# A change to a kernel

A Trainium2 kernel in Tile for eight cores. Each change is traced through the code before it is run; then its result is given, and at the end why.

## The inputs

From the reference program:

~~~python
kernel_name = 'mk_prb_d1_jaxref_r8_00089e'
~~~

The reference program's inputs, by name, type and shape, before any split over the cores:

~~~text
L0_attn_hidden_states: bfloat16 [4, 1024, 256]
L0_attn_W_in: bfloat16 [256, 4640]
L0_attn_b_in: bfloat16 [4640]
L0_attn_conv_w: bfloat16 [2560, 4]
L0_attn_conv_b: bfloat16 [2560]
L0_attn_A_log: bfloat16 [32]
L0_attn_D_param: bfloat16 [32]
L0_attn_dt_bias: bfloat16 [32]
L0_attn_norm_w: bfloat16 [2048]
L0_attn_W_out: bfloat16 [2048, 256]
L0_attn_b_out: bfloat16 [256]
L0_attn_mup_vector: bfloat16 [4640]
L0_ffn_W_router: bfloat16 [8, 256]
L0_ffn_W_sgate: bfloat16 [1, 256]
L0_ffn_Ws_gate_up: bfloat16 [256, 1408]
L0_ffn_Ws_down: bfloat16 [704, 256]
L0_ffn_We_gate_up: bfloat16 [8, 256, 352]
L0_ffn_We_down: bfloat16 [8, 176, 256]
~~~

## The kernel

This version passes the check below. Parts that the changes do not touch are left out, as marked.

~~~python
import ml_dtypes
import numpy as np
from concourse import bass, mybir
from concourse.libnrt import (
    PhysicalAddress,
    get_dma_mask_from_physical,
    logical_to_physical_core_id,
)
ACT = mybir.ActivationFunctionType
OP = mybir.AluOpType
BF = mybir.dt.bfloat16
F32 = mybir.dt.float32
AX = mybir.AxisListType
NT = 4
T = 512
NJ = 20
NH = 32
NF = 17
BIG = 30000.0
LN88 = 4.4773368
K_SEG = 117
def input_shard_spec():
    return {"L0_attn_hidden_states": (("core_a", "core_b"), None, None)}
def _consts():
    p = np.arange(128)
    ident = np.eye(128, dtype=np.float32)
    same = (p[:, None] // 64) == (p[None, :] // 64)
    upto = (same & (p[:, None] <= p[None, :])).astype(np.float32)
    after = (same & (p[:, None] > p[None, :])).astype(np.float32)
    ind = [np.repeat((p // 64 == c).astype(np.float32)[:, None], 128, 1) for c in (0, 1)]
    mean = np.zeros((128, 8, 8), np.float32)
    rows = np.zeros((128, 8, 128), np.float32)
    for gi in range(8):
        mean[:, gi, gi] = 1.0 / 256
        rows[gi, gi, :] = 1.0
    mean, rows = mean.reshape(128, 64), rows.reshape(128, 1024)
    ones = np.ones((128, 128), np.float32)
    id32 = (p[:, None] % 32 == np.arange(32)[None, :]).astype(np.float32)
    eye64 = (p[:, None] % 64 == np.arange(64)[None, :]).astype(np.float32)
# ... lines 40 to 42 left out
    for sp in range(3):
        for c in range(2):
            vc[:, 111 + sp * 2 + c] = (p // 64) == c
    small = np.concatenate([ident, upto, after, ind[0], ind[1], ones, id32, eye64, vc, mean, rows], 1)
    r = np.zeros((128, 1024), np.float32)
    col = np.arange(1024)
    for sp in range(3):
        for h in range(16):
            r[sp * 16 + h] = (col // 64) == h
# ... lines 52 to 54 left out
def _peer(arm, rank):
    base = arm.logical - arm.logical % 8
    pa = PhysicalAddress.from_phys(
        logical_to_physical_core_id(base + rank, arm.node_id_4), node_id=arm.node_id_4
    )
    return pa, get_dma_mask_from_physical(arm.pa.phys, pa.phys)
def kernel(tc, ins, outs):
    nc = tc.nc
    ins = {k: t[tuple(slice(None) for _ in t.shape)] for k, t in ins.items()}
    out = outs[0][:, :, :]
    x_in = ins["L0_attn_hidden_states"]
    w_in = ins["L0_attn_W_in"]
# ... lines 67 to 73 left out
    def open_pool(**kw):
        cm = kw.pop("kind")(**kw)
        pool = cm.__enter__()
# ... lines 77 to 79 left out
    wk = open_pool(kind=tc.sbuf_pool, name="wk", bufs=2)
# ... lines 81 to 83 left out
    dr = open_pool(kind=tc.tile_pool, name="dr", bufs=1, space=bass.MemoryType.DRAM)
    def S(shape, dt, name, tag=None):
        return sb.tile(shape, dt, name=name, tag=tag or name)
    def PB(name, dt=F32, shape=(128, 512)):
        return mmp.tile(list(shape), dt, name=name, tag="mm")
    def BIGP(name):
        return big.tile([128, 4, 512], F32, name=name, tag="big")
# ... lines 91 to 93 left out
    x_sb = S([128, NT, 256], BF, "x_sb")
    nc.sync.dma_start(
        out=x_sb[:], in_=x_in[0, bass.ds(half * T, T), :].rearrange("(i p) d -> p i d", p=128)
    )
    xh = S([3, 256], BF, "xh")
    nc.scalar.dma_start(out=xh[:], in_=x_in[0, 509:512, :])
    par = S([128, 1], F32, "par")
    nc.sync.dma_start(out=par[:], in_=par_dram[bass.ds(half, 1), :].rearrange("a p -> p a"))
    cst = S([128, small_np.shape[1]], BF, "cst")
    nc.scalar.dma_start(out=cst[:], in_=small_dram[:, :])
    ident = cst[:, 0:128]
    upto = cst[:, 128:256]
    after = cst[:, 256:384]
    ind = [cst[:, 384:512], cst[:, 512:640]]
    ones = cst[:, 640:768]
    id32 = cst[:, 768:800]
    eye64 = cst[:, 800:864]
    vconst = cst[:, 864:992]
# ... lines 112 to 118 stand in the diff
    nc.scalar.dma_start(out=vr[0:36, :], in_=ins["L0_attn_b_in"][0:4608].rearrange("(j p) -> j p", p=128))
    nc.scalar.dma_start(out=vr[36:72, :], in_=ins["L0_attn_mup_vector"][0:4608].rearrange("(j p) -> j p", p=128))
    nc.scalar.dma_start(out=vr[72:88, :], in_=ins["L0_attn_norm_w"].rearrange("(j p) -> j p", p=128))
    cw = S([NJ, 512], BF, "cw")
    nc.scalar.dma_start(out=cw[:], in_=ins["L0_attn_conv_w"].rearrange("(j p) k -> j (p k)", p=128))
    cb = S([128, NJ, 32], BF, "cb")
    cbv = ins["L0_attn_conv_b"].rearrange("(j r q) -> r j q", r=4, q=32)
    for r in range(4):
        nc.scalar.dma_start(out=cb[32 * r : 32 * r + 1, :, :], in_=cbv[r : r + 1, :, :])
    for q in range(4):
        nc.sync.dma_start(
            out=winx[:, :, q * 512 : q * 512 + 512], in_=wv[:, :, 2048 + q * 512 : 2560 + q * 512]
        )
    hv = S([128, 5, 32], BF, "hv")
    for n, ap in enumerate(
        (
            ins["L0_attn_b_in"][4608:4640],
            ins["L0_attn_mup_vector"][4608:4640],
            ins["L0_attn_dt_bias"],
            ins["L0_attn_A_log"],
            ins["L0_attn_D_param"],
        )
    ):
        nc.scalar.dma_start(out=hv[:, n, :], in_=ap.partition_broadcast(128))
    wr = S([9, 256], BF, "wr")
    nc.scalar.dma_start(out=wr[0:8, :], in_=ins["L0_ffn_W_router"][:, :])
    nc.scalar.dma_start(out=wr[8:9, :], in_=ins["L0_ffn_W_sgate"][:, :])
    bo = S([128, 256], BF, "bo")
    nc.scalar.dma_start(out=bo[:], in_=ins["L0_attn_b_out"].partition_broadcast(128))
    wgu = S([128, 2, 2, 2112], BF, "wgu", "B")
    wg, wu = wgu[:, 0], wgu[:, 1]
    we = ins["L0_ffn_We_gate_up"]
    wsv = ins["L0_ffn_Ws_gate_up"]
    for k in range(2):
        ks = slice(k * 128, (k + 1) * 128)
        for dst, c0, s0 in ((wg, 0, 0), (wu, 176, 704)):
            nc.sync.dma_start(
                out=dst[:, k, 0:1408].rearrange("p (e c) -> p e c", e=8),
                in_=we[:, ks, c0 : c0 + 176].rearrange("e p c -> p e c"),
            )
            nc.sync.dma_start(out=dst[:, k, 1408:2112], in_=wsv[ks, s0 : s0 + 704])
    wd = S([128, NF, 256], BF, "wd")
    nc.sync.dma_start(
        out=wd[:, 0:11, :], in_=ins["L0_ffn_We_down"].flatten_outer_dims().rearrange("(j p) d -> p j d", p=128)
    )
    nc.sync.dma_start(
        out=wd[:, 11:16, :], in_=ins["L0_ffn_Ws_down"][0:640, :].rearrange("(j p) d -> p j d", p=128)
    )
    nc.sync.dma_start(out=wd[0:64, 16, :], in_=ins["L0_ffn_Ws_down"][640:704, :])
    for q in range(2):
        nc.sync.dma_start(out=winz[:, :, q * 1024 : (q + 1) * 1024], in_=wv[:, :, q * 1024 : (q + 1) * 1024])
    rrs = [S([128, 2, 1024], BF, "rr%d" % n) for n in range(2)]
# ... lines 171 to 216 stand in the diff
        pe.transpose(tw[:, k, :], cwk[:, k, :], ident[0:NJ, 0:NJ])
    wconv = S([128, NJ, 4], F32, "wconv")
    v.tensor_tensor(
        wconv[:].rearrange("p j k -> p k j"), tw[:], mup[:, 16:36].unsqueeze(1).broadcast_to([128, 4, NJ]), OP.mult
# ... lines 221 to 238 stand in the diff
            pe.matmul(
                dps[:, i, :],
                xnT[:, k, i * 128 : (i + 1) * 128],
                winx[:, k, 2560:2592],
# ... lines 243 to 275 stand in the diff
            pe.matmul(
                sums[:, m, :],
                mat,
                las[:, n].rearrange("p i h -> p (i h)"),
                start=(n == 0),
                stop=(n == 2),
# ... lines 282 to 340 stand in the diff
        for src in (xnT, xnTl):
            for k in range(2):
                pe.matmul(
                    rps[:, i, :],
                    src[:, k, i * 128 : (i + 1) * 128],
                    wrT[:, k, 0:9],
# ... lines 347 to 356 left out
    v.tensor_tensor(ex[:, :, 0:8], lg[:, :, 0:8], mx[:, :, 0:1].broadcast_to([128, NT, 8]), OP.subtract)
    v.tensor_scalar(ex[:, :, 8:9], lg[:, :, 8:9], -1.0, 80.0, OP.mult, OP.min)
    a.activation(ex[:], ex[:], ACT.Exp)
    sm = S([128, NT, 2], F32, "sm")
    v.tensor_reduce(sm[:, :, 0:1], ex[:, :, 0:8], AX.X, OP.add)
    v.tensor_scalar(sm[:, :, 1:2], ex[:, :, 8:9], 1.0, None, OP.add)
    v.reciprocal(sm[:], sm[:])
    cwt = S([128, NT, 10], BF, "cwt")
    msk = S([128, NT, 8], F32, "msk")
    v.tensor_tensor(msk[:], lg[:, :, 0:8], mx[:, :, 1:2].broadcast_to([128, NT, 8]), OP.is_ge)
# ... lines 367 to 372 stand in the diff
    cwT = S([9, NT, 128], BF, "cwT")
    v.tensor_copy(cwT[:], cwp[:])
    scr2 = dr.tile([9, T], BF, name="scr2")
    nc.sync.dma_start(out=scr2[:], in_=cwT[:].rearrange("e i t -> e (i t)"))
    def gate_rows(j):
        t = cbp_pool.tile([128, T], BF, name="cbc", tag="cbc")
        q = j * 128
        end = min(q + 128, 2112)
        while q < end:
            e = min(q // 176, 8)
            nxt = end if e == 8 else min(end, (e + 1) * 176)
            nc.sync.dma_start(
                out=t[q - j * 128 : nxt - j * 128, :], in_=scr2[e, :].partition_broadcast(nxt - q)
# ... lines 386 to 478 stand in the diff
            x_tok[:, i, 16:18, :].rearrange("p j (g s) -> p (j g) s", g=4).unsqueeze(2).broadcast_to([128, 8, 4, 32]),
            wdec[:, i].rearrange("p (g r) -> p g r", r=4).unsqueeze(3).broadcast_to([128, 8, 4, 32]),
            OP.mult,
        )
        sp = [PB("sp0"), PB("sp1")]
        for gi in range(8):
            for r in range(4):
                h = gi * 4 + r
                for c in range(2):
                    pe.matmul(
                        sp[c][32 * r : 32 * r + 32, gi * 64 : gi * 64 + 64],
                        bw[64 * c : 64 * c + 64, gi, r, :],
                        x_tok[64 * c : 64 * c + 64, i, h // 2, (h % 2) * 64 : (h % 2) * 64 + 64],
# ... lines 492 to 499 stand in the diff
            t0 = i * 128 + c * 64
            for gh in range(2):
                for r in range(4):
                    rs = slice(32 * r, 32 * r + 32)
                    col = (i * 2 + gh) * 64
                    pe.matmul(
                        cbp[64 * c : 64 * c + 64, r, col : col + 64],
                        bc_ch[rs, gh, t0 : t0 + 64],
                        bc_ch[rs, 2 + gh, t0 : t0 + 64],
                        start=True,
                        stop=True,
                    )
    cbm = S([128, NT, 2, 4, 64], BF, "cbm")
    for i in range(NT):
        v.tensor_copy(
# ... lines 515 to 563 stand in the diff
            pe.matmul(
# ... lines 565 to 689 stand in the diff
~~~

## The check

Each version is built for the chip and then run in the instruction-level simulator with its race detector on. The run must end, and the outputs must be finite and agree with the reference within bounds. A version can fail by a data race, a semaphore race, a deadlock, NaN or inf, wrong values, a read of memory that it has not written, or a refusal by the build. The simulator fills memory that was never written with NaN and refuses most reads of bytes that still belong to an earlier tile. Tile gives a tile its slot at its first write; tiles of one tag take their slots in the order in which the code first writes them, while other ready work may be reordered; a deadlock over slots is found when the kernel is built.

## Change 1, to the kernel above

~~~diff
--- before.py
+++ after.py
@@ -112,7 +112,7 @@
     mean = cst[:, 992:1056].rearrange("p (a b) -> p a b", a=8)
     rows = cst[0:8, 1056:2080].rearrange("p (a b) -> p a b", a=8)
     winx = S([128, 2, 2592], BF, "winx", "D")
-    winz = S([128, 2, 2048], BF, "winz")
+    winz = S([128, 2, 2048], BF, "winz", "Z")
     wv = w_in.rearrange("(k p) c -> p k c", p=128)
     nc.sync.dma_start(out=winx[:, :, 2048:2592], in_=wv[:, :, 4096:4640])
     vr = S([88, 128], BF, "vr")
@@ -171,46 +171,41 @@
     for n in range(2):
         for hf in range(2):
             nc.sync.dma_start(out=rrs[n][:, hf, :], in_=r_dram[:, :])
-    mhalf = S([128, 128], F32, "mhalf")
-    g.memset(mhalf[:], -0.5)
-    def norm_rows(dst_hi, dst_lo, src, np_, nm):
-        st = wk.tile([np_, 6], F32, name="st" + nm, tag="st" + nm)
-        mv = wk.tile([np_, 2], F32, name="mv" + nm, tag="mv" + nm)
-        xn = wk.tile([np_, 256], F32, name="xn" + nm, tag="xn" + nm)
-        v.bn_stats(st[:], src)
-        v.bn_aggr(mv[:], st[:])
-        v.tensor_scalar(mv[:, 1:2], mv[:, 1:2], 1e-5, None, OP.add)
-        g.tensor_tensor(mv[:, 1:2], mv[:, 1:2], mhalf[0:np_, 0:1], OP.pow)
-        v.tensor_scalar(xn[:], src, mv[:, 0:1], mv[:, 1:2], OP.subtract, OP.mult)
-        v.tensor_copy(dst_hi, xn[:])
-        if dst_lo is not None:
-            v.tensor_sub(dst_lo, xn[:], dst_hi)
+    mv = S([128, 5, 2], F32, "mv")
+    g.memset(mv[:], 1.0)
+    eps = S([128, 1], F32, "eps")
+    g.memset(eps[:], 1e-5)
+    rstd = S([128, 5], F32, "rstd")
+    xnh = S([3, 256], BF, "xnh")
     xn_b = wk.tile([128, 2, NT, 256], BF, name="xn_b", tag="gt")
     xn_hi, xn_lo = xn_b[:, 0], xn_b[:, 1]
     xnT = S([128, 2, T], BF, "xnT")
     xnTl = wk.tile([128, 2, T], BF, name="xnTl", tag="rb")
-    xnh = S([3, 256], BF, "xnh")
     xnTh = S([128, 2, 4], BF, "xnTh")
-    for i in range(NT):
-        norm_rows(xn_hi[:, i, :], xn_lo[:, i, :], x_sb[:, i, :], 128, "a")
-    norm_rows(xnh[:], None, xh[:], 3, "h")
-    tp = PB("tp_hi", BF, (128, 2, T))
-    for k in range(2):
-        for i in range(NT):
-            pe.transpose(tp[:, k, i * 128 : (i + 1) * 128], xn_hi[:, i, k * 128 : (k + 1) * 128], ident)
-    v.tensor_copy(xnT[:], tp[:])
-    tph = PB("tp_h", BF, (128, 2, 4))
-    for k in range(2):
-        pe.transpose(tph[:, k, 0:3], xnh[:, k * 128 : (k + 1) * 128], ident[0:3, 0:3])
-    v.tensor_copy(xnTh[:, :, 0:3], tph[:, :, 0:3])
+    srcs = [x_sb[:, i, :] for i in range(NT)] + [xh[:]]
+    for i, src in enumerate(srcs):
+        n = src.shape[0]
+        st = wk.tile([n, 6], F32, name="bst", tag="bst%d" % n)
+        v.bn_stats(st[:], src)
+        v.bn_aggr(mv[0:n, i, :], st[:])
+    a.activation(rstd[:], mv[:, :, 1], ACT.Sqrt, bias=eps[:, 0:1])
+    v.reciprocal(rstd[:], rstd[:])
+    for i in range(NT):
+        v.tensor_scalar(xn_hi[:, i, :], x_sb[:, i, :], mv[:, i, 0:1], rstd[:, i : i + 1], OP.subtract, OP.mult)
+    v.tensor_scalar(xnh[:], xh[:], mv[0:3, 4, 0:1], rstd[0:3, 4:5], OP.subtract, OP.mult)
+    xf = wk.tile([128, NT, 256], F32, name="xf", tag="sq")
+    for i in range(NT):
+        g.tensor_scalar(xf[:, i, :], x_sb[:, i, :], mv[:, i, 0:1], rstd[:, i : i + 1], OP.subtract, OP.mult)
+    g.tensor_tensor(xn_lo, xf[:], xn_hi, OP.subtract)
+    order_eng = {mybir.EngineType.PE, mybir.EngineType.Activation}
+    man = tc.manual_schedule(engines=order_eng)
+    man.__enter__()
     vecs = S([128, 88], F32, "vecs")
     tv = PB("tv", BF, (128, 88))
     pe.transpose(tv[:], vr[:], ident[0:88, 0:88])
     v.tensor_copy(vecs[:], tv[:])
-    b_c = lambda j: vecs[:, j : j + 1]
     mup = vecs[:, 36:72]
-    bz = S([128, 16], F32, "bz")
-    v.tensor_mul(bz[:], vecs[:, 0:16], mup[:, 0:16])
+    bx = vecs[:, 16:36]
     tw = PB("tw", BF, (128, 4, NJ))
     cwk = cw[:].rearrange("j (p k) -> j k p", k=4)
     for k in range(4):
@@ -221,18 +216,42 @@
     )
     diag = S([128, NJ * 4, 32], BF, "diag", "C")
     wcf = wconv[:].rearrange("p j k -> p (j k)")
-    for c0 in (0, 40):
-        v.tensor_tensor(
-            diag[:, c0 : c0 + 40, :],
-            id32.unsqueeze(1).broadcast_to([128, 40, 32]),
-            wcf[:, c0 : c0 + 40].unsqueeze(2).broadcast_to([128, 40, 32]),
+    for eng, c0, c1 in ((v, 64, 80), (g, 0, 32), (g, 32, 64)):
+        eng.tensor_tensor(
+            diag[:, c0:c1, :],
+            id32.unsqueeze(1).broadcast_to([128, c1 - c0, 32]),
+            wcf[:, c0:c1].unsqueeze(2).broadcast_to([128, c1 - c0, 32]),
             OP.mult,
         )
+    tp = PB("tp_hi", BF, (128, 2, T))
+    for i in range(NT):
+        for k in range(2):
+            pe.transpose(tp[:, k, i * 128 : (i + 1) * 128], xn_hi[:, i, k * 128 : (k + 1) * 128], ident)
+    v.tensor_copy(xnT[:, 0, :], tp[:, 0, :])
+    a.copy(xnT[:, 1, :], tp[:, 1, :])
+    tph = PB("tp_h", BF, (128, 2, 4))
+    for k in range(2):
+        pe.transpose(tph[:, k, 0:3], xnh[:, k * 128 : (k + 1) * 128], ident[0:3, 0:3])
+    v.tensor_copy(xnTh[:, :, 0:3], tph[:, :, 0:3])
     twr = PB("twr", BF, (128, 2, 10))
     for k in range(2):
         pe.transpose(twr[:, k, 0:9], wr[:, k * 128 : (k + 1) * 128], ident[0:9, 0:9])
     wrT = S([128, 2, 10], BF, "wrT")
     v.tensor_copy(wrT[:, :, 0:9], twr[:, :, 0:9])
+    bz = S([128, 16], F32, "bz")
+    v.tensor_mul(bz[:], vecs[:, 0:16], mup[:, 0:16])
+    xp = S([128, NJ, 516], BF, "xp", "A")
+    x_tok = S([128, NT, NJ, 128], BF, "x_tok")
+    def in_proj(j, on_act):
+        ps = PB("inx")
+        for k in range(2):
+            pe.matmul(ps[:], winx[:, k, j * 128 : (j + 1) * 128], xnT[:, k, :], start=(k == 0), stop=(k == 1))
+        if on_act:
+            a.activation(xp[:, j, 4:516], ps[:], ACT.Identity, bias=bx[:, j : j + 1])
+        else:
+            v.tensor_scalar(xp[:, j, 4:516], ps[:], bx[:, j : j + 1], None, OP.add)
+    for j in (16, 17, 18, 19):
+        in_proj(j, j % 2)
     dps = PB("dps", F32, (128, NT, 32))
     for i in range(NT):
         for k in range(2):
@@ -243,33 +262,52 @@
                 start=(k == 0),
                 stop=(k == 1),
             )
-    hb = S([128, 2, 32], F32, "hb")
-    v.tensor_tensor(hb[:, 0, :], hv[:, 0, :], hv[:, 1, :], OP.mult)
-    v.tensor_tensor(hb[:, 0, :], hb[:, 0, :], hv[:, 2, :], OP.add)
+    hb = S([128, 32], F32, "hb")
+    v.tensor_tensor(hb[:], hv[:, 0, :], hv[:, 1, :], OP.mult)
+    v.tensor_tensor(hb[:], hb[:], hv[:, 2, :], OP.add)
     dt = S([128, NT, 32], F32, "dt")
     bch = lambda ap: ap.unsqueeze(1).broadcast_to([128, NT, 32])
     v.tensor_tensor(dt[:], dps[:], bch(hv[:, 1, :]), OP.mult)
-    v.tensor_tensor(dt[:], dt[:], bch(hb[:, 0, :]), OP.add)
+    v.tensor_tensor(dt[:], dt[:], bch(hb[:]), OP.add)
     a.activation(dt[:], dt[:], ACT.Softplus)
     lnd = S([128, NT, 32], F32, "lnd")
     v.tensor_scalar(lnd[:], dt[:], 1e-37, None, OP.max)
+    in_proj(0, 0)
+    in_proj(1, 1)
     a.activation(lnd[:], lnd[:], ACT.Ln)
     la = S([128, NT, 32], F32, "la")
     v.tensor_tensor(la[:], lnd[:], bch(hv[:, 3, :]), OP.add)
     v.tensor_scalar(la[:], la[:], LN88, None, OP.min)
+    in_proj(2, 0)
+    in_proj(3, 1)
     a.activation(la[:], la[:], ACT.Exp)
     v.tensor_scalar(la[:], la[:], -1.0, None, OP.mult)
-    def split3(src, dsts, nm):
+    def split3(src, dsts, nm, shape):
         rem = src
         for n, d in enumerate(dsts):
             v.tensor_copy(d, rem)
             if n < 2:
                 nr = wk.tile([128, 128], F32, name="rem" + nm, tag="rem")
-                nrv = nr[:].rearrange("p (i h) -> p i h", i=NT)
+                nrv = nr[:].rearrange("p (i h) -> p i h", i=shape)
                 v.tensor_sub(nrv, rem, d)
                 rem = nrv
     las = S([128, 3, NT, 32], BF, "las")
-    split3(la[:], [las[:, n] for n in range(3)], "a")
+    split3(la[:], [las[:, n] for n in range(3)], "a", NT)
+    for j in range(4, 16):
+        in_proj(j, j % 2)
+    halo = PB("halo", F32, (128, NJ, 4))
+    for j in range(NJ):
+        for k in range(2):
+            pe.matmul(
+                halo[:, j, 0:3],
+                winx[:, k, j * 128 : (j + 1) * 128],
+                xnTh[:, k, 0:3],
+                start=(k == 0),
+                stop=(k == 1),
+            )
+    hal = S([128, NJ, 3], F32, "hal")
+    v.tensor_tensor(hal[:], halo[:, :, 0:3], bx.unsqueeze(2).broadcast_to([128, NJ, 3]), OP.add)
+    v.tensor_scalar(xp[:, :, 1:4], hal[:], par[:, 0:1], None, OP.mult)
     sums = PB("sums", F32, (128, 4, 128))
     for m, mat in enumerate((upto, after, ind[0], ind[1])):
         for n in range(3):
@@ -282,59 +320,11 @@
             )
     esum = S([128, 4, NT, 32], F32, "esum")
     a.activation(esum[:].rearrange("p m i h -> p m (i h)"), sums[:], ACT.Exp)
-    cum = S([128, NT, 32], F32, "cum")
-    v.tensor_copy(cum[:].rearrange("p i h -> p (i h)"), sums[:, 0, :])
-    wdec = S([128, NT, 32], BF, "wdec")
-    v.tensor_tensor(wdec[:], esum[:, 1], dt[:], OP.mult)
-    dec = S([128, 2, NT, 8], F32, "dec")
-    for r in range(4):
-        v.tensor_copy(
-            dec[32 * r : 32 * r + 32],
-            esum[32 * r : 32 * r + 32, 2:4].rearrange("p c i (g r) -> p c i g r", r=4)[:, :, :, :, r],
-        )
-    vt = S([128, NT, 32], F32, "vt")
-    v.tensor_sub(vt[:], lnd[:], cum[:])
-    vpad = wk.tile([128, NT, 2, 128], BF, name="vpad", tag="rb")
-    v.tensor_copy(
-        vpad[:].rearrange("p i f c -> p (i f) c"), vconst.unsqueeze(1).broadcast_to([128, 2 * NT, 128])
-    )
-    rem = vt[:].rearrange("p i (f h) -> p (i f) h", f=2)
-    vpv = vpad[:].rearrange("p i f c -> p (i f) c")
-    for n in range(3):
-        d = vpv[:, :, n * 16 : (n + 1) * 16]
-        v.tensor_copy(d, rem)
-        if n < 2:
-            nr = wk.tile([128, 128], F32, name="remv", tag="rem")
-            nrv = nr[:].rearrange("p (i h) -> p i h", i=8)
-            v.tensor_sub(nrv, rem, d)
-            rem = nrv
-    cs = S([128, NT, 3, 32], BF, "cs")
-    split3(cum[:], [cs[:, :, n, :] for n in range(3)], "c")
-    lps = PB("lps", BF, (128, 8, 128))
-    for u in range(8):
-        pe.transpose(lps[:, u, :], vpv[:, u, :], ident)
-    lt = S([128, 8, 128], BF, "lt")
-    v.tensor_copy(lt[:], lps[:])
-    cps = PB("cps", BF, (96, NT, 128))
-    for i in range(NT):
-        pe.transpose(cps[:, i, :], cs[:, i].rearrange("p n h -> p (n h)"), ident)
-    cumT = S([96, NT, 128], BF, "cumT")
-    v.tensor_copy(cumT[:], cps[:])
-    scr = dr.tile([3, 32, NT, 2, 64], BF, name="scr")
-    nc.sync.dma_start(out=scr[:].rearrange("n h i c t -> (n h) i (c t)"), in_=cumT[:])
-    def seg_rows(i):
-        for n in range(3):
-            nc.sync.dma_start(
-                out=rrs[i % 2][111 + 2 * n : 113 + 2 * n].rearrange("c f (h t) -> c (f h) t", t=64),
-                in_=scr[n, :, i].rearrange("h c t -> c h t"),
-            )
-    seg_rows(0)
-    seg_rows(1)
     tpl = PB("tp_lo", BF, (128, 2, T))
     for k in range(2):
         for i in range(NT):
             pe.transpose(tpl[:, k, i * 128 : (i + 1) * 128], xn_lo[:, i, k * 128 : (k + 1) * 128], ident)
-    a.copy(xnTl[:], tpl[:])
+    v.tensor_copy(xnTl[:], tpl[:])
     rps = PB("rps", F32, (128, NT, 9))
     for i in range(NT):
         n = 0
@@ -367,6 +357,73 @@
     v.tensor_mul(msk[:], msk[:], ex[:, :, 0:8])
     v.tensor_tensor(cwt[:, :, 0:8], msk[:], sm[:, :, 0:1].broadcast_to([128, NT, 8]), OP.mult)
     v.tensor_copy(cwt[:, :, 8:9], sm[:, :, 1:2])
+    wdec = S([128, NT, 32], BF, "wdec")
+    v.tensor_tensor(wdec[:], esum[:, 1], dt[:], OP.mult)
+    dec = S([128, 8, 8], F32, "dec")
+    for r in range(4):
+        v.tensor_copy(
+            dec[32 * r : 32 * r + 32].rearrange("p (i c) g -> p c i g", c=2),
+            esum[32 * r : 32 * r + 32, 2:4].rearrange("p c i (g r) -> p c i g r", r=4)[:, :, :, :, r],
+        )
+    pfin = S([128, 8, 8], F32, "pfin")
+    g.memset(pfin[:, 7, :], 1.0)
+    for n in range(6, -1, -1):
+        g.tensor_tensor(pfin[:, n, :], pfin[:, n + 1, :], dec[:, n + 1, :], OP.mult)
+    diagp = wk.tile([128, 8, 8, 32], BF, name="diagp", tag="sq")
+    g.tensor_tensor(
+        diagp[:].rearrange("p n g q -> p (n g) q"),
+        id32.unsqueeze(1).broadcast_to([128, 64, 32]),
+        pfin[:].rearrange("p n g -> p (n g)").unsqueeze(2).broadcast_to([128, 64, 32]),
+        OP.mult,
+    )
+    cvb = BIGP("cvb")
+    conv_no = [0]
+    def conv_group(i, js):
+        w = len(js) * 32
+        c0 = (conv_no[0] % 2) * 256
+        conv_no[0] += 1
+        for r in range(4):
+            pe.matmul(
+                cvb[:, r, c0 : c0 + w],
+                ones[32 * r : 32 * r + 1, :],
+                cb[32 * r : 32 * r + 1, js[0] : js[0] + len(js), :],
+                start=True,
+                stop=False,
+                skip_group_check=True,
+            )
+        for n, j in enumerate(js):
+            for k in range(4):
+                for r in range(4):
+                    rs = slice(32 * r, 32 * r + 32)
+                    pe.matmul(
+                        cvb[:, r, c0 + n * 32 : c0 + n * 32 + 32],
+                        xp[rs, j, 1 + k + i * 128 : 129 + k + i * 128],
+                        diag[rs, j * 4 + k, :],
+                        start=False,
+                        stop=(k == 3),
+                        skip_group_check=True,
+                    )
+        a.activation(
+            x_tok[:, i, js[0] : js[0] + len(js), :].rearrange("p j (r q) -> p j r q", r=4),
+            cvb[:, :, c0 : c0 + w].rearrange("p r (j q) -> p j r q", q=32),
+            ACT.Silu,
+        )
+    for i in range(NT):
+        conv_group(i, [16, 17, 18, 19])
+    cum = S([128, NT, 32], F32, "cum")
+    v.tensor_copy(cum[:].rearrange("p i h -> p (i h)"), sums[:, 0, :])
+    vt = S([128, NT, 32], F32, "vt")
+    v.tensor_sub(vt[:], lnd[:], cum[:])
+    vpad = wk.tile([128, NT, 2, 128], BF, name="vpad", tag="rb")
+    v.tensor_copy(
+        vpad[:].rearrange("p i f c -> p (i f) c"), vconst.unsqueeze(1).broadcast_to([128, 2 * NT, 128])
+    )
+    vpv = vpad[:].rearrange("p i f c -> p (i f) c")
+    split3(
+        vt[:].rearrange("p i (f h) -> p (i f) h", f=2), [vpv[:, :, n * 16 : (n + 1) * 16] for n in range(3)], "v", 8
+    )
+    cs = S([128, NT, 3, 32], BF, "cs")
+    split3(cum[:], [cs[:, :, n, :] for n in range(3)], "c", NT)
     cwp = PB("cwp", BF, (9, NT, 128))
     for i in range(NT):
         pe.transpose(cwp[:, i, :], cwt[:, i, 0:9], ident)
@@ -386,93 +443,44 @@
             )
             q = nxt
         return t
-    xp = S([128, NJ, 516], BF, "xp", "A")
-    x_tok = S([128, NT, NJ, 128], BF, "x_tok")
-    order = [16, 17, 18, 19] + list(range(16))
-    halo = PB("halo", F32, (128, NJ, 4))
-    for n, j in enumerate(order):
-        c0 = j * 128
-        for k in range(2):
-            pe.matmul(halo[:, j, 0:3], winx[:, k, c0 : c0 + 128], xnTh[:, k, 0:3], start=(k == 0), stop=(k == 1))
-    bx = vecs[:, 16:36]
-    hal = S([128, NJ, 3], F32, "hal")
-    v.tensor_tensor(hal[:], halo[:, :, 0:3], bx.unsqueeze(2).broadcast_to([128, NJ, 3]), OP.add)
-    v.tensor_scalar(xp[:, :, 1:4], hal[:], par[:, 0:1], None, OP.mult)
-    def conv_group(js):
-        for i in range(NT):
-            cv = BIGP("cv")
-            w = len(js) * 32
-            assert js == list(range(js[0], js[0] + len(js)))
-            for r in range(4):
-                pe.matmul(
-                    cv[:, r, 0:w],
-                    ones[32 * r : 32 * r + 1, :],
-                    cb[32 * r : 32 * r + 1, js[0] : js[0] + len(js), :],
-                    start=True,
-                    stop=False,
-                    skip_group_check=True,
-                )
-            for n, j in enumerate(js):
-                for k in range(4):
-                    for r in range(4):
-                        rs = slice(32 * r, 32 * r + 32)
-                        pe.matmul(
-                            cv[:, r, n * 32 : n * 32 + 32],
-                            xp[rs, j, 1 + k + i * 128 : 129 + k + i * 128],
-                            diag[rs, j * 4 + k, :],
-                            start=False,
-                            stop=(k == 3),
-                            skip_group_check=True,
-                        )
-            a.activation(
-                x_tok[:, i, js[0] : js[0] + len(js), :].rearrange("p j (r q) -> p j r q", r=4),
-                cv[:, :, 0:w].rearrange("p r (j q) -> p j r q", q=32),
-                ACT.Silu,
-            )
-    for n, j in enumerate(order):
-        c0 = j * 128
-        ps = PB("inx")
-        for k in range(2):
-            pe.matmul(ps[:], winx[:, k, c0 : c0 + 128], xnT[:, k, :], start=(k == 0), stop=(k == 1))
-        if n % 2 == 0:
-            v.tensor_scalar(xp[:, j, 4:516], ps[:], bx[:, j : j + 1], None, OP.add)
-        else:
-            a.activation(xp[:, j, 4:516], ps[:], ACT.Identity, bias=bx[:, j : j + 1])
-        if n == 3:
-            conv_group([16, 17, 18, 19])
-        elif n == 11:
-            conv_group(list(range(0, 8)))
-    conv_group(list(range(8, 16)))
-    wo = S([128, 16, 256], BF, "wo", "D")
-    nc.sync.dma_start(out=wo[:], in_=ins["L0_attn_W_out"].rearrange("(j p) d -> p j d", p=128))
-    for j in range(16):
-        g.tensor_scalar(wo[:, j, :], wo[:, j, :], vecs[:, 72 + j : 73 + j], None, OP.mult)
-    dskip = S([128, NH, 64], BF, "dskip", "C")
-    g.tensor_tensor(
-        dskip[:],
-        eye64.unsqueeze(1).broadcast_to([128, NH, 64]),
-        hv[:, 4, :].unsqueeze(2).broadcast_to([128, NH, 64]),
-        OP.mult,
-    )
-    bc_ch = wk.tile([128, 4, T], BF, name="bc_ch", tag="mt")
-    ce = S([128, NT, 8, 128], BF, "ce")
+    lps = PB("lps", BF, (128, 8, 128))
+    for u in range(8):
+        pe.transpose(lps[:, u, :], vpv[:, u, :], ident)
+    lt = S([128, 8, 128], BF, "lt")
+    v.tensor_copy(lt[:], lps[:])
+    cps = PB("cps", BF, (96, NT, 128))
+    for i in range(NT):
+        pe.transpose(cps[:, i, :], cs[:, i].rearrange("p n h -> p (n h)"), ident)
+    cumT = S([96, NT, 128], BF, "cumT")
+    v.tensor_copy(cumT[:], cps[:])
+    scr = dr.tile([3, 32, NT, 2, 64], BF, name="scr")
+    nc.scalar.dma_start(out=scr[:].rearrange("n h i c t -> (n h) i (c t)"), in_=cumT[:])
+    def seg_rows(i):
+        for n in range(3):
+            nc.scalar.dma_start(
+                out=rrs[i % 2][111 + 2 * n : 113 + 2 * n].rearrange("c f (h t) -> c (f h) t", t=64),
+                in_=scr[n, :, i].rearrange("h c t -> c h t"),
+            )
+    seg_rows(0)
+    seg_rows(1)
+    hid = S([128, NF, T], BF, "hid")
+    gate = {}
+    def ffn_up(j):
+        m = min(128, 2112 - j * 128)
+        ga = PB("ga")
+        ua = PB("ua")
+        for dst, w in ((ga, wg), (ua, wu)):
+            for k in range(2):
+                pe.matmul(dst[0:m, :], w[:, k, j * 128 : j * 128 + m], xnT[:, k, :], start=(k == 0), stop=(k == 1))
+        cbc = gate[j] = gate_rows(j) if j <= 11 else gate[11]
+        sg = wk.tile([128, 512], BF, name="sg", tag="sg")
+        a.activation(sg[0:m, :], ga[0:m, :], ACT.Silu)
+        v.tensor_mul(sg[0:m, :], sg[0:m, :], cbc[0:m, :])
+        v.tensor_mul(hid[0:m, j, :], ua[0:m, :], sg[0:m, :])
+    bc_ch = wk.tile([128, 4, T], BF, name="bc_ch", tag="gt")
+    ce = S([128, NT, 8, 128], BF, "ce", "D")
     sloc = S([128, 2 * NT, 512], BF, "sloc")
-    for i in range(NT):
-        bp = PB("bp", BF, (128, 4, 128))
-        for n in range(4):
-            pe.transpose(bp[:, n, :], x_tok[:, i, 16 + n, :], ident)
-        v.tensor_copy(bc_ch[:, :, i * 128 : (i + 1) * 128], bp[:])
-        ct = wk.tile([128, 8, 4, 32], BF, name="ct", tag="rb")
-        v.tensor_tensor(
-            ct[:],
-            x_tok[:, i, 18:20, :].rearrange("p j (g s) -> p (j g) s", g=4).unsqueeze(2).broadcast_to([128, 8, 4, 32]),
-            esum[:, 0, i].rearrange("p (g r) -> p g r", r=4).unsqueeze(3).broadcast_to([128, 8, 4, 32]),
-            OP.mult,
-        )
-        cp = PB("cp", BF, (128, 8, 128))
-        for gi in range(8):
-            pe.transpose(cp[:, gi, :], ct[:, gi].rearrange("p r s -> p (r s)"), ident)
-        a.copy(ce[:, i], cp[:])
+    def chunk_states(i):
         bw = wk.tile([128, 8, 4, 32], BF, name="bw", tag="bw")
         v.tensor_tensor(
             bw[:],
@@ -492,8 +500,98 @@
                         start=True,
                         stop=True,
                     )
-        for c in range(2):
-            a.copy(sloc[:, 2 * i + c, :], sp[c][:])
+        v.tensor_copy(sloc[:, 2 * i, :], sp[0][:])
+        a.copy(sloc[:, 2 * i + 1, :], sp[1][:])
+    def c_rows(i):
+        bp = PB("bp", BF, (128, 4, 128))
+        for n in range(4):
+            pe.transpose(bp[:, n, :], x_tok[:, i, 16 + n, :], ident)
+        v.tensor_copy(bc_ch[:, :, i * 128 : (i + 1) * 128], bp[:])
+        ct = wk.tile([128, 8, 4, 32], BF, name="ct", tag="rb")
+        g.tensor_tensor(
+            ct[:],
+            x_tok[:, i, 18:20, :].rearrange("p j (g s) -> p (j g) s", g=4).unsqueeze(2).broadcast_to([128, 8, 4, 32]),
+            esum[:, 0, i].rearrange("p (g r) -> p g r", r=4).unsqueeze(3).broadcast_to([128, 8, 4, 32]),
+            OP.mult,
+        )
+        return ct
+    def c_scaled(i, ct):
+        cp = PB("cp", BF, (128, 8, 128))
+        for gi in range(8):
+            pe.transpose(cp[:, gi, :], ct[:, gi].rearrange("p r s -> p (r s)"), ident)
+        v.tensor_copy(ce[:, i], cp[:])
+    cts = {}
+    for i in range(NT):
+        conv_group(i, list(range(0, 8)))
+        conv_group(i, list(range(8, 16)))
+        if i:
+            chunk_states(i - 1)
+        cts[i] = c_rows(i)
+        ffn_up(2 * i)
+        if i:
+            c_scaled(i - 1, cts[i - 1])
+        ffn_up(2 * i + 1)
+    chunk_states(3)
+    ffn_up(8)
+    c_scaled(3, cts[3])
+    sfp = PB("sfp")
+    for n in range(8):
+        for gi in range(8):
+            for r in range(4):
+                rs = slice(32 * r, 32 * r + 32)
+                pe.matmul(
+                    sfp[rs, gi * 64 : gi * 64 + 64],
+                    diagp[rs, n, gi, :],
+                    sloc[rs, n, gi * 64 : gi * 64 + 64],
+                    start=(n == 0 and gi == 0),
+                    stop=(n == 7),
+                    skip_group_check=True,
+                )
+    sfin = S([128, 512], BF, "sfin")
+    a.copy(sfin[:], sfp[:])
+    st0 = S([128, 512], BF, "st0")
+    g.memset(st0[:], 0.0)
+    sts = [st0] + [S([128, 512], BF, "st%d" % n) for n in range(1, 8)]
+    groups = [list(range(8))]
+    with tc.collective(replica_groups=groups, shared_outs=[st0[:]], sems=1) as cc:
+        for arm in tc.SwitchCoreId([mybir.EngineType.Pool], n=128):
+            rank = arm.logical % 8
+            pa, mask = _peer(arm, rank ^ 1)
+            if rank % 2 == 0:
+                cc.remote_dma(
+                    st0[:], sfin[:], remote_sem=cc.sems[0], pid=pa.pnc, routing_id=pa.rid, dma_engine_mask=mask
+                )
+            else:
+                cc.wait_entry_barrier(synchronizes=[st0[:]])
+                cc.wait_inc(cc.sems[0], bin(mask).count("1"), acquire=[st0[:]])
+    for n in range(7):
+        tmp = wk.tile([128, 512], F32, name="rtmp", tag="rtmp")
+        g.tensor_tensor(
+            tmp[:].rearrange("p (g q) -> p g q", q=64),
+            sts[n][:].rearrange("p (g q) -> p g q", q=64),
+            dec[:, n, :].unsqueeze(2).broadcast_to([128, 8, 64]),
+            OP.mult,
+        )
+        g.tensor_tensor(sts[n + 1][:], tmp[:], sloc[:, n, :], OP.add)
+    for j in range(9, NF):
+        ffn_up(j)
+    sz = S([128, 16, T], BF, "sz", "B")
+    for j in range(16):
+        zp = PB("zp")
+        for k in range(2):
+            pe.matmul(zp[:], winz[:, k, j * 128 : (j + 1) * 128], xnT[:, k, :], start=(k == 0), stop=(k == 1))
+        a.activation(sz[:, j, :], zp[:], ACT.Silu, bias=bz[:, j : j + 1], scale=mup[:, j : j + 1])
+    wo = S([128, 16, 256], BF, "wo", "Z")
+    nc.sync.dma_start(out=wo[:], in_=ins["L0_attn_W_out"].rearrange("(j p) d -> p j d", p=128))
+    for j in range(16):
+        v.tensor_scalar(wo[:, j, :], wo[:, j, :], vecs[:, 72 + j : 73 + j], None, OP.mult)
+    dskip = S([128, NH, 64], BF, "dskip", "C")
+    g.tensor_tensor(
+        dskip[:],
+        eye64.unsqueeze(1).broadcast_to([128, NH, 64]),
+        hv[:, 4, :].unsqueeze(2).broadcast_to([128, NH, 64]),
+        OP.mult,
+    )
     cbp = BIGP("cbp")
     for i in range(NT):
         for c in range(2):
@@ -515,49 +613,32 @@
             cbm[:, i],
             cbp[:, :, i * 128 : (i + 1) * 128].rearrange("p r (f t) -> p f r t", f=2),
         )
-    st0 = S([128, 512], BF, "st0")
-    g.memset(st0[:], 0.0)
-    sts = [st0] + [S([128, 512], BF, "st%d" % n) for n in range(1, 9)]
-    groups = [list(range(8))]
-    with tc.collective(replica_groups=groups, shared_outs=[st0[:]], sems=1) as cc:
-        for arm in tc.SwitchCoreId([mybir.EngineType.Pool], n=128):
-            rank = arm.logical % 8
-            if rank % 2 == 1:
-                _, mask = _peer(arm, rank ^ 1)
-                cc.wait_entry_barrier(synchronizes=[st0[:]])
-                cc.wait_inc(cc.sems[0], bin(mask).count("1"), acquire=[st0[:]])
-        for n in range(8):
-            tmp = wk.tile([128, 512], F32, name="rtmp", tag="rtmp")
-            g.tensor_tensor(
-                tmp[:].rearrange("p (g q) -> p g q", q=64),
-                sts[n][:].rearrange("p (g q) -> p g q", q=64),
-                dec[:, n % 2, n // 2, :].unsqueeze(2).broadcast_to([128, 8, 64]),
-                OP.mult,
-            )
-            g.tensor_tensor(sts[n + 1][:], tmp[:], sloc[:, n, :], OP.add)
-        for arm in tc.SwitchCoreId([mybir.EngineType.Pool], n=128):
-            rank = arm.logical % 8
-            if rank % 2 == 0:
-                pa, mask = _peer(arm, rank ^ 1)
-                cc.remote_dma(
-                    st0[:], sts[8][:], remote_sem=cc.sems[0], pid=pa.pnc, routing_id=pa.rid, dma_engine_mask=mask
-                )
-    hid = S([128, NF, T], BF, "hid", "A")
-    for j in range(NF):
-        m = min(128, 2112 - j * 128)
-        ga = PB("ga")
-        ua = PB("ua")
-        for dst, w in ((ga, wg), (ua, wu)):
-            for k in range(2):
-                pe.matmul(dst[0:m, :], w[:, k, j * 128 : j * 128 + m], xnT[:, k, :], start=(k == 0), stop=(k == 1))
-        cbc = gate_rows(j) if j <= 11 else cbc
-        sg = wk.tile([128, 512], BF, name="sg", tag="sg")
-        a.activation(sg[0:m, :], ga[0:m, :], ACT.Silu)
-        v.tensor_mul(sg[0:m, :], sg[0:m, :], cbc[0:m, :])
-        v.tensor_mul(hid[0:m, j, :], ua[0:m, :], sg[0:m, :])
     acc = S([128, NT, 256], F32, "acc")
     g.tensor_tensor(acc[:], x_sb[:], bo[:].unsqueeze(1).broadcast_to([128, NT, 256]), OP.add)
-    for i in range(NT):
+    mall = S([128, NT, NH, 64], BF, "mall", "A")
+    mts = [mall[:, i] for i in range(NT)]
+    def within(i):
+        for qd in range(4):
+            sgp = PB("sgp")
+            pe.matmul(
+                sgp[:],
+                lt[0:K_SEG, i * 2 + qd // 2, :],
+                rrs[i % 2][0:K_SEG, qd // 2, (qd % 2) * 512 : (qd % 2) * 512 + 512],
+                start=True,
+                stop=True,
+            )
+            ee = wk.tile([128, 512], BF, name="ee", tag="ee")
+            a.activation(ee[:], sgp[:], ACT.Exp)
+            v.tensor_tensor(
+                mts[i][:, qd * 8 : qd * 8 + 8, :].rearrange("p (g r) t -> p g r t", r=4),
+                ee[:].rearrange("p (g r t) -> p g r t", g=2, r=4),
+                cbm[:, i, qd // 2, (qd % 2) * 2 : (qd % 2) * 2 + 2, :].unsqueeze(2).broadcast_to([128, 2, 4, 64]),
+                OP.mult,
+            )
+        v.tensor_add(mts[i], mts[i], dskip[:])
+        if i + 2 < NT:
+            seg_rows(i + 2)
+    def ffn_down(i):
         fp = PB("fp", F32, (128, 256))
         for j in range(NF):
             m = min(128, 2112 - j * 128)
@@ -565,125 +646,123 @@
                 fp[:], hid[0:m, j, i * 128 : (i + 1) * 128], wd[0:m, j, :], start=(j == 0), stop=(j == NF - 1)
             )
         v.tensor_tensor(acc[:, i, :], fp[:], acc[:, i, :], OP.add)
-    sz = S([128, 16, T], BF, "sz", "B")
-    for j in range(16):
-        zp = PB("zp")
-        for k in range(2):
-            pe.matmul(zp[:], winz[:, k, j * 128 : (j + 1) * 128], xnT[:, k, :], start=(k == 0), stop=(k == 1))
-        a.activation(sz[:, j, :], zp[:], ACT.Silu, bias=bz[:, j : j + 1], scale=mup[:, j : j + 1])
-    gat = S([128, 8, NT, 256], BF, "gat", "A")
+    gat = dr.tile([8, NT, 128, 256], BF, name="gat")
     osb = S([128, NT, 256], BF, "osb")
-    g.memset(gat[:].rearrange("p r i d -> p (r i d)").bitcast(F32), 0.0)
-    with tc.collective(replica_groups=groups, shared_outs=[gat[:]], sems=NT, stream="gather") as cc:
-        for i in range(NT):
-            mt = wk.tile([128, NH, 64], BF, name="mt", tag="mt")
-            for qd in range(4):
-                sgp = PB("sgp")
+    def scan_out(i):
+        mt = mts[i]
+        yp = BIGP("yp")
+        ypv = yp[:].rearrange("p (c f) n -> p c f n", c=2)
+        for h in range(NH):
+            gi, r = h // 4, h % 4
+            ct_, hh = r // 2, h % 2
+            for c in range(2):
+                cs_ = slice(64 * c, 64 * c + 64)
                 pe.matmul(
-                    sgp[:],
-                    lt[0:K_SEG, i * 2 + qd // 2, :],
-                    rrs[i % 2][0:K_SEG, qd // 2, (qd % 2) * 512 : (qd % 2) * 512 + 512],
-                    start=True,
-                    stop=True,
+                    ypv[64 * hh : 64 * hh + 64, c, ct_, gi * 64 : gi * 64 + 64],
+                    x_tok[cs_, i, h // 2, hh * 64 : hh * 64 + 64],
+                    mt[cs_, h, :],
+                    start=(gi == 0),
+                    stop=False,
+                    skip_group_check=True,
                 )
-                ee = wk.tile([128, 512], BF, name="ee", tag="ee")
-                a.activation(ee[:], sgp[:], ACT.Exp)
+        for gi in range(8):
+            for c in range(2):
+                for r in range(4):
+                    ct_, hh = r // 2, r % 2
+                    rs = slice(32 * r, 32 * r + 32)
+                    pe.matmul(
+                        ypv[64 * hh : 64 * hh + 64, c, ct_, gi * 64 : gi * 64 + 64],
+                        sts[2 * i + c][rs, gi * 64 : gi * 64 + 64],
+                        ce[rs, i, gi, c * 64 : c * 64 + 64],
+                        start=False,
+                        stop=True,
+                        skip_group_check=True,
+                    )
+        gt = wk.tile([128, 16, 128], BF, name="gt", tag="gt")
+        gtv = gt[:].rearrange("p (g f) t -> p f g t", f=2)
+        szv = sz[:].rearrange("p (g f) t -> p f g t", f=2)
+        for c in range(2):
+            for f in range(2):
                 v.tensor_tensor(
-                    mt[:, qd * 8 : qd * 8 + 8, :].rearrange("p (g r) t -> p g r t", r=4),
-                    ee[:].rearrange("p (g r t) -> p g r t", g=2, r=4),
-                    cbm[:, i, qd // 2, (qd % 2) * 2 : (qd % 2) * 2 + 2, :].unsqueeze(2).broadcast_to([128, 2, 4, 64]),
+                    gtv[:, f, :, c * 64 : c * 64 + 64],
+                    ypv[:, c, f, :].rearrange("p (g t) -> p g t", t=64),
+                    szv[:, f, :, i * 128 + c * 64 : i * 128 + c * 64 + 64],
                     OP.mult,
                 )
-            if i + 2 < NT:
-                seg_rows(i + 2)
-            yp = BIGP("yp")
-            ypv = yp[:].rearrange("p (c f) n -> p c f n", c=2)
-            for h in range(NH):
-                gi, r = h // 4, h % 4
-                ct_, hh = r // 2, h % 2
-                for c in range(2):
-                    dst = ypv[64 * hh : 64 * hh + 64, c, ct_, gi * 64 : gi * 64 + 64]
-                    cs_ = slice(64 * c, 64 * c + 64)
-                    xw = x_tok[cs_, i, h // 2, hh * 64 : hh * 64 + 64]
-                    pe.matmul(dst, xw, dskip[cs_, h, :], start=(gi == 0), stop=False, skip_group_check=True)
-                for c in range(2):
-                    dst = ypv[64 * hh : 64 * hh + 64, c, ct_, gi * 64 : gi * 64 + 64]
-                    cs_ = slice(64 * c, 64 * c + 64)
-                    xw = x_tok[cs_, i, h // 2, hh * 64 : hh * 64 + 64]
-                    pe.matmul(dst, xw, mt[cs_, h, :], start=False, stop=False, skip_group_check=True)
-            for gi in range(8):
-                for c in range(2):
-                    for r in range(4):
-                        ct_, hh = r // 2, r % 2
-                        rs = slice(32 * r, 32 * r + 32)
-                        pe.matmul(
-                            ypv[64 * hh : 64 * hh + 64, c, ct_, gi * 64 : gi * 64 + 64],
-                            sts[2 * i + c][rs, gi * 64 : gi * 64 + 64],
-                            ce[rs, i, gi, c * 64 : c * 64 + 64],
-                            start=False,
-                            stop=True,
-                            skip_group_check=True,
-                        )
-            gt = wk.tile([128, 16, 128], BF, name="gt", tag="gt")
-            gtv = gt[:].rearrange("p (g f) t -> p f g t", f=2)
-            szv = sz[:].rearrange("p (g f) t -> p f g t", f=2)
-            for c in range(2):
-                for f in range(2):
-                    v.tensor_tensor(
-                        gtv[:, f, :, c * 64 : c * 64 + 64],
-                        ypv[:, c, f, :].rearrange("p (g t) -> p g t", t=64),
-                        szv[:, f, :, i * 128 + c * 64 : i * 128 + c * 64 + 64],
-                        OP.mult,
-                    )
-            sq = wk.tile([128, 16, 128], BF, name="sq", tag="sq")
-            v.tensor_mul(sq[:], gt[:], gt[:])
-            vp = PB("vp", F32, (8, 128))
-            for j in range(16):
-                pe.matmul(vp[:], mean[:, j // 2, :], sq[:, j, :], start=(j == 0), stop=(j == 15))
-            vs = wk.tile([8, 128], F32, name="vs", tag="vs")
-            v.tensor_scalar(vs[:], vp[:], 1e-5, None, OP.add)
-            rs8 = wk.tile([8, 128], BF, name="rs8", tag="rs8")
-            g.tensor_tensor(rs8[:], vs[:], mhalf[0:8, :], OP.pow)
-            rb = wk.tile([128, 8, 128], BF, name="rb", tag="rb")
-            for q in range(2):
-                rbp = PB("rbp", F32, (128, 4, 128))
-                for n in range(4):
-                    pe.matmul(rbp[:, n, :], rows[:, 4 * q + n, :], rs8[:], start=True, stop=True)
-                a.copy(rb[:, 4 * q : 4 * q + 4, :], rbp[:])
-            yn = wk.tile([128, 16, 128], BF, name="yn", tag="sq")
-            v.tensor_tensor(
-                yn[:].rearrange("p (g f) t -> p g f t", f=2),
-                gt[:].rearrange("p (g f) t -> p g f t", f=2),
-                rb[:].unsqueeze(2).broadcast_to([128, 8, 2, 128]),
-                OP.mult,
-            )
-            op = PB("op", F32, (128, 256))
-            for j in range(16):
-                pe.matmul(op[:], yn[:, j, :], wo[:, j, :], start=(j == 0), stop=(j == 15))
-            v.tensor_tensor(osb[:, i, :], op[:], acc[:, i, :], OP.add)
-            for arm in tc.SwitchCoreId([mybir.EngineType.Pool], n=128):
-                rank = arm.logical % 8
-                if rank != 0:
-                    pa, mask = _peer(arm, 0)
-                    cc.remote_dma(
-                        gat[:, rank, i, :],
-                        osb[:, i, :],
-                        remote_sem=cc.sems[i],
-                        pid=pa.pnc,
-                        routing_id=pa.rid,
-                        dma_engine_mask=mask,
-                    )
-                else:
-                    total = 0
-                    for src in range(1, 8):
-                        base = arm.logical - rank
-                        spa = logical_to_physical_core_id(base + src, arm.node_id_4)
-                        total += bin(get_dma_mask_from_physical(spa, arm.pa.phys)).count("1")
-                    if i == 0:
-                        cc.wait_entry_barrier(synchronizes=[gat[:]])
-                    cc.wait_inc(cc.sems[i], total, acquire=[gat[:, :, i, :]])
-            ov = out.rearrange("b s d -> (b s) d").rearrange("(r i p) d -> i p r d", r=8, p=128)
-            nc.sync.dma_start(out=ov[i][:, 1:8, :], in_=gat[:, 1:8, i, :])
-            nc.sync.dma_start(out=ov[i][:, 0, :], in_=osb[:, i, :])
+        sq = wk.tile([128, 16, 128], BF, name="sq", tag="sq")
+        a.activation(sq[:], gt[:], ACT.Square)
+        return gt, sq
+    def norm_out(i, gt, sq):
+        vp = PB("vp", F32, (8, 128))
+        for j in range(16):
+            pe.matmul(vp[:], mean[:, j // 2, :], sq[:, j, :], start=(j == 0), stop=(j == 15))
+        s8 = wk.tile([8, 128], F32, name="s8", tag="s8")
+        a.activation(s8[:], vp[:], ACT.Sqrt, bias=eps[0:8, 0:1])
+        rs8 = wk.tile([8, 128], BF, name="rs8", tag="rs8")
+        with nc.allow_low_precision("the factor multiplies bf16 operands"):
+            v.reciprocal(rs8[:], s8[:])
+        rb = wk.tile([128, 8, 128], BF, name="rb", tag="rb")
+        for q in range(2):
+            rbp = PB("rbp", F32, (128, 4, 128))
+            for n in range(4):
+                pe.matmul(rbp[:, n, :], rows[:, 4 * q + n, :], rs8[:], start=True, stop=True)
+            a.copy(rb[:, 4 * q : 4 * q + 4, :], rbp[:])
+        yn = wk.tile([128, 16, 128], BF, name="yn", tag="sq")
+        v.tensor_tensor(
+            yn[:].rearrange("p (g f) t -> p g f t", f=2),
+            gt[:].rearrange("p (g f) t -> p g f t", f=2),
+            rb[:].unsqueeze(2).broadcast_to([128, 8, 2, 128]),
+            OP.mult,
+        )
+        return yn
+    ov = out.rearrange("b s d -> (b s) d").rearrange("(r i p) d -> i p r d", r=8, p=128)
+    def project(cc, i, yn):
+        op = PB("op", F32, (128, 256))
+        for j in range(16):
+            pe.matmul(op[:], yn[:, j, :], wo[:, j, :], start=(j == 0), stop=(j == 15))
+        v.tensor_tensor(osb[:, i, :], op[:], acc[:, i, :], OP.add)
+        for arm in tc.SwitchCoreId([mybir.EngineType.Pool], n=128):
+            rank = arm.logical % 8
+            if rank != 0:
+                pa, mask = _peer(arm, 0)
+                cc.remote_dma(
+                    gat[rank, i],
+                    osb[:, i, :],
+                    remote_sem=cc.sems[i],
+                    pid=pa.pnc,
+                    routing_id=pa.rid,
+                    dma_engine_mask=mask,
+                )
+            else:
+                total = 0
+                for src in range(1, 8):
+                    base = arm.logical - rank
+                    spa = logical_to_physical_core_id(base + src, arm.node_id_4)
+                    total += bin(get_dma_mask_from_physical(spa, arm.pa.phys)).count("1")
+                if i == 0:
+                    cc.wait_entry_barrier(synchronizes=[gat[:]])
+                cc.wait_inc(cc.sems[i], total, acquire=[gat[:, i]])
+        nc.sync.dma_start(out=ov[i][:, 1:8, :], in_=gat[1:8, i].rearrange("r p d -> p r d"))
+        nc.sync.dma_start(out=ov[i][:, 0, :], in_=osb[:, i, :])
+    with tc.collective(replica_groups=groups, shared_outs=[gat[:]], sems=NT, stream="gather") as cc:
+        within(0)
+        ffn_down(0)
+        within(1)
+        ffn_down(1)
+        y = {}
+        y[0] = scan_out(0)
+        within(2)
+        ffn_down(2)
+        within(3)
+        ffn_down(3)
+        yn = norm_out(0, *y[0])
+        y[1] = scan_out(1)
+        project(cc, 0, yn)
+        for i in range(1, NT):
+            yn = norm_out(i, *y[i])
+            if i + 1 < NT:
+                y[i + 1] = scan_out(i + 1)
+            project(cc, i, yn)
+    man.__exit__(None, None, None)
     for cm in reversed(pools):
         cm.__exit__(None, None, None)
~~~

### Trace

1. Hunks in order.
 - winz goes to tag "Z".
 - The norm is rewritten around mv, eps, rstd and xf (tag "sq"). A manual order opens for PE and Activation.
 - diag is built on two engines, and transposes are reordered.
 - in_proj is pulled forward to fill xp and is interleaved with the dt chain. halo is moved.
 - The router moves ahead of the segment rows. dec becomes [128,8,8]; pfin and diagp (tag "sq") are new.
 - conv uses one "big" tile, cvb, in column halves. The scr and seg_rows DMAs move to the scalar queue.
 - hid gets its own tag, bc_ch goes to "gt", ce to "D", wo to "Z", mall to "A".
 - sfp and sfin send the final state early, and the recurrence runs 7 steps.
 - dskip is folded into mall, and gat moves to DRAM without its memset.

2. Norm. `g.memset(mv[:], 1.0)` fills all 128x5x2 before bn_aggr overwrites rows 0:n. Trip i=0 writes mv[0:128,0,:]; i=4 writes mv[0:3,4,:]. The Sqrt reads mv[:, :, 1], so rows 3..127 of column 4 hold 1.0 and are finite. sqrt(var+1e-5) followed by reciprocal equals the old power of -0.5. xn_lo = xf - xn_hi keeps the split, and both GpSimd operands lie in SBUF.

3. Are xp, winx and xnT ready for in_proj? xnT halves 0 and 1 are written by `v.tensor_copy(xnT[:, 0, :]...)` and `a.copy(xnT[:, 1, :]...)`. The j values are 16..19, then 0..3, then 4..15, which makes 20 rows. halo fills columns 1:4, and conv reads from column 1, so column 0 is never read.

4. cvb. For i=0, js 16..19: w=128, c0=0. The four such groups leave conv_no=4. The next group has c0=0, w=256, and its successor c0=256, ending at 512, within a bank. Does the start=True of a second half spoil the first? It clears written-bits over the bank, but the earlier half's last tap was issued earlier on PE, and matmuls complete in program order per the Trainium skill's page "TensorE: Matmul & The Clock Gate". Bits alone are cleared; data stay for the Silu. Can PE write half 1 while ACT reads half 0 of the same bank? It is one tile, and Tile orders same-bank accesses of two engines within a tensor. Bank r takes only row tile r. This costs overlap, not correctness.

5. Shared single tags.
 - "D": ce is first written in c_scaled(0), after the last winx readers (in_proj, dps, halo).
 - "A": mall follows the last conv_group, the last reader of xp.
 - "B": sz follows ffn_up(16).
 - "Z": wo follows the sixteen zp products that read winz.
 - "C": dskip follows the last use of diag.
 Every release is emitted before the new first write, so no cycle forms here.

6. Two-slot wk tags.
 - "gt": xn_b, bc_ch, gt0, gt1, gt2, gt3. gt0 needs xn_b (last read by the tp_lo transposes), gt1 needs bc_ch (read by cbp), gt2 needs gt0, whose reader yn is in norm_out(0); scan_out(2) comes after norm_out(1).
 - "sq": xf, diagp, sq0, yn0, sq1, yn1. sq1 needs sq0, read by vp in norm_out(0). yn1 needs yn0, read in project(0), emitted before norm_out(1).
 - - "rb": xnTl, vpad, ct0, ct1, ct2, ct3, then the four rb tiles of norm_out. ct2 needs ct0, freed by c_scaled(0) in trip 1; ct3 needs ct1, freed in trip 2.
 Does the fixed PE and ACT order invert any of these? PE meets c_scaled(i-1) before c_rows(i+1), so no.

7. Space. hid adds 17,408 B and sfin 1,024. ce loses 8,192, tag "mt" 2x4,096, the old xn tags about 4,096, st8 1,024, mhalf 512. The sum shrinks.

8. State send. dec index n = 2i+c matches the view "(i c) g". pfin[7]=1, pfin[6]=dec[7], pfin[0]=dec[1]...dec[7]. The final state from zero is the sum of pfin[n]*sloc[n], which sfp forms. Its start is true only at n=0, gi=0 for each r, clearing quadrant r of the bank; gi=1..7 at n=0 then overwrite and n>0 accumulates. Row tile r writes quadrant r alone. The skill's PSUM page reports collisions between row tiles in one bank and one quadrant, while different column tiles may share a bank on disjoint partitions. That suspicion ends without a shared quadrant.

9. First collective. Even ranks send sfin to the odd peer's st0; odd ranks wait on the popcount of the mask with acquire=[st0[:]]. Even ranks do not depend on odd data, so no ring of waits exists. The later recurrence n=0..6 writes sts[1..7]; scan_out uses at most sts[7]. st0's memset precedes the shared entry.

10. Scalar DMAs. seg_rows(i+2) follows the four Exp of within(i) on ACT and waits on sgp reads of rrs[i%2], whose PSUM slots those Exp release. scan_out(0) follows within(1), and within(2) comes after seg_rows(2). No inversion.

11. dskip. mts[i] is written by four qd trips of 8 heads, then dskip is added. The skip matmul is thereby merged; yp's start=(gi == 0) now sits on the mt matmul and fires once per (c, ct, hh). Bf16 rounding of the sum is small. norm_out: reciprocal to bf16 is under allow_low_precision; mean gives the 1/256 sum, so Sqrt plus eps is right.

12. gat. It is `dr.tile([8, NT, 128, 256], BF)`, a DRAM tile, and the memset is gone. On rank 0, slices 1..7 of each i are written by the peers and acquired by `cc.wait_inc(cc.sems[i], total, acquire=[gat[:, i]])` before the sync DMA reads gat[1:8, i]; slice 0 is not read, since osb supplies it. On ranks 1..7 the same DMA reads local gat bytes that nobody writes and copies them to those ranks' own out. Does that fail? Those bytes are NaN in the simulator. No compute engine reads them; they land only in rows 1..7 of a non-root out. In the passing version those rows held zeros and could not match the reference, so the non-root out is not what is compared. Whether finiteness is tested on every core, or whether an unwritten DRAM read is refused, the printed lines do not settle. This is the open risk; on rank 0 itself the data are complete.

13. Is a remote DMA into DRAM legal? The skill's hang page speaks of a remote DMA into HBM, so such a target exists; how the builder addresses it is not printed.

14. Weighing. Tags, banks, matmul starts, ordering and arithmetic all close. The one live exposure is the uninitialised gat on ranks 1..7, which would show as NaN if every core's output were examined. The riskiest new access on the root, the read of gat[1:8, i], is closed by the wait_inc with acquire. The forecast is a pass, with clear doubt kept for gat.

Verdict before the run: it passes the check (chance of passing: 57 in 100).

### Result

The version produced NaN or inf.

~~~text
concourse.bass_interp.WorkerFailure: Worker process crashed during simulation: 7 (exit code 1)
Worker 7 raised bass_rust.NonfiniteError: gat_3084 has 229376 nan elements, 100%
~~~

## Trying a fix

Step 12 found it: worker 7 copies `gat[1:8, i]` although nothing writes its own `gat`. 7 x 128 x 256 = 229376 elements, 100% NaN, as the message says of `gat_3084`. The repair supplies local zeros in rows 1 to 7 before the collective, keeping `gat` in DRAM.

~~~diff
--- before.py
+++ after.py
@@ -649,4 +649,7 @@
     gat = dr.tile([8, NT, 128, 256], BF, name="gat")
     osb = S([128, NT, 256], BF, "osb")
+    g.memset(osb[:], 0.0)
+    for r in range(1, 8):
+        nc.sync.dma_start(out=gat[r].rearrange("i p d -> p i d"), in_=osb[:])
     def scan_out(i):
         mt = mts[i]
~~~

Seven DMAs fill 4 x 128 x 256 elements each, so all four later reads find written bytes. `osb` lends its zeros and needs no new space; `project` overwrites it only after the DMAs have read it. The new risk is order on rank 0: the peers' writes must follow the zeros, which the entry barrier over `shared_outs=[gat[:]]` should give, as it did for the removed memset. A hidden wrong value or race further on remains possible. Chance of passing: 77 in 100.

The patched version passed the check.

The run confirms that defined bytes in rows 1 to 7 of `gat` suffice; the patched version was not run on a chip. The patch cures the fault and gives up part of the change: a fill returns, and the first write of `osb` in `project` now waits for seven DMAs. A rank-0 arm around the read of `gat[1:8, i]` is another place, but it would leave those rows of `out` unwritten on the other ranks.

## Why change 1 failed

The check's rule decides: memory that was never written is filled with NaN, and a DMA that copies it reads it like any other access. In the passing kernel `g.memset(gat[:].rearrange("p r i d -> p (r i d)").bitcast(F32), 0.0)` ran on every core and protected the same unguarded `dma_start`.

On a chip only the checker objects: ranks 1 to 7 would copy stale DRAM bytes into their own `out`, which held zeros in the passing kernel, while rank 0 reads bytes that its peers wrote.

The trace in hindsight. Step 12 went wrong at its close. It had the right read and the right value, then set them aside because no compute engine reads the bytes and the non-root rows are not compared, and called the finiteness test unsettled.

Not being compared with the reference is a different matter from being finite. The text of the check already rules out "NaN or inf" and "a read of memory that it has not written", and it makes no exception for DMA reads or for other cores. Step 14 then forecast a pass over a fault that is certain on every schedule.

Step 9 says that odd ranks "wait on the popcount of the mask", which is loose. By default `cc.wait_inc` holds no engine; that core's later accesses of `st0` wait. Its conclusion does not change.

To carry over. When a change drops the fill of a gather buffer, check on every core, not only the receiving one, who writes the bytes that an unguarded DMA after the rank arms reads.
